# A change to a kernel

A Trainium2 kernel in Tile for eight cores. Each change is traced through the code before it is run; then its result is given, and at the end why.

## The reference

~~~python
import numpy as np
import jax
import jax.numpy as jnp
def _softmax(x, axis=-1):
    return jax.nn.softmax(x, axis=axis)
def _gelu(x):
    return jax.nn.gelu(x, approximate=True)
def _silu(x):
    return jax.nn.silu(x)
def _sigmoid(x):
    return jax.nn.sigmoid(x)
def _layernorm(x, axis=-1, eps=1e-05):
    m = jnp.mean(x, axis=axis, keepdims=True)
    v = jnp.var(x, axis=axis, keepdims=True)
    return (x - m) / jnp.sqrt(v + eps)
def _scatter_add(tgt, idx, src, axis=0):
    return tgt.at[idx].add(src)
def _segment_sum(src, seg, n):
    return jax.ops.segment_sum(src, seg, n)
kernel_name = 'mk_seq_preln_d1_jaxref_r8_57d99f'
def setup_float32(seed: int=0):
    np.random.seed(seed)
    _w = jnp.asarray
    def _L0_attn_setup():
        import jax, jax.numpy as jnp
        import numpy as np
        D = 128
        HEAD_DIM = 64
        NHEADS = D // HEAD_DIM
        def _attention(x, wq_w, wq_b, wk_w, wk_b, wv_w, wv_b, wo_w, wo_b):
            B, S, _ = x.shape
            q = x @ wq_w.T + wq_b
            k = x @ wk_w.T + wk_b
            v = x @ wv_w.T + wv_b
            q = q.reshape(B, S, NHEADS, HEAD_DIM).transpose(0, 2, 1, 3)
            k = k.reshape(B, S, NHEADS, HEAD_DIM).transpose(0, 2, 1, 3)
            v = v.reshape(B, S, NHEADS, HEAD_DIM).transpose(0, 2, 1, 3)
            scale = jnp.sqrt(jnp.asarray(HEAD_DIM, dtype=x.dtype))
            logits = jnp.einsum('bhik,bhjk->bhij', q, k) / scale
            A = jax.nn.softmax(logits, axis=-1)
            preout = jnp.einsum('bhij,bhjd->bhid', A, v)
            preout = preout.transpose(0, 2, 1, 3).reshape(B, S, D)
            return preout @ wo_w.T + wo_b
        key = jax.random.key(0)
        ks = jax.random.split(key, 9)
        B, S = (4, 256)
        scale = 1.0 / np.sqrt(D)
        inp = {'x': jax.random.normal(ks[0], (B, S, D), dtype=jnp.float32)}
        names = ['wq', 'wk', 'wv', 'wo']
        for i, n in enumerate(names):
            inp[n + '_w'] = jax.random.normal(ks[1 + 2 * i], (D, D), dtype=jnp.float32) * scale
            inp[n + '_b'] = jax.random.normal(ks[2 + 2 * i], (D,), dtype=jnp.float32) * scale
        return inp
    _L0_attn_in = _L0_attn_setup()
    def _L0_ffn_setup():
        import jax, jax.numpy as jnp
        import numpy as np
        BLOCK = 16
        _GRID = jnp.array([0.0, 0.5, 1.0, 1.5, 2.0, 3.0, 4.0, 6.0], dtype=jnp.float32)
        _MID = jnp.array([0.25, 0.75, 1.25, 1.75, 2.5, 3.5, 5.0], dtype=jnp.float32)
        def fp4_quant_dequant(x):
            shape = x.shape
            xb = x.reshape(shape[:-1] + (shape[-1] // BLOCK, BLOCK))
            scale = jnp.max(jnp.abs(xb), axis=-1, keepdims=True) / 6.0
            scale = jnp.maximum(scale, jnp.float32(1e-12))
            xn = xb / scale
            idx = jnp.searchsorted(_MID, jnp.abs(xn))
            q = _GRID[idx] * jnp.sign(xn) * scale
            return q.reshape(shape)
        def fp4_linear(x, w):
            xq = fp4_quant_dequant(x)
            wq = fp4_quant_dequant(w)
            return jnp.einsum('bsk,nk->bsn', xq, wq)
        key = jax.random.key(0)
        k1, k2, k3, k4 = jax.random.split(key, 4)
        H, I = (128, 352)
        x = jax.random.normal(k1, (4, 512, H), dtype=jnp.float32)
        w_gate = jax.random.normal(k2, (I, H), dtype=jnp.float32) * 0.02
        w_up = jax.random.normal(k3, (I, H), dtype=jnp.float32) * 0.02
        w_down = jax.random.normal(k4, (H, I), dtype=jnp.float32) * 0.02
        return {'x': x, 'w_gate': w_gate, 'w_up': w_up, 'w_down': w_down}
    _L0_ffn_in = _L0_ffn_setup()
    _d = {'L0_attn_x': _L0_attn_in['x'], 'L0_attn_wq_w': _L0_attn_in['wq_w'], 'L0_attn_wq_b': _L0_attn_in['wq_b'], 'L0_attn_wk_w': _L0_attn_in['wk_w'], 'L0_attn_wk_b': _L0_attn_in['wk_b'], 'L0_attn_wv_w': _L0_attn_in['wv_w'], 'L0_attn_wv_b': _L0_attn_in['wv_b'], 'L0_attn_wo_w': _L0_attn_in['wo_w'], 'L0_attn_wo_b': _L0_attn_in['wo_b'], 'L0_ffn_w_gate': _L0_ffn_in['w_gate'], 'L0_ffn_w_up': _L0_ffn_in['w_up'], 'L0_ffn_w_down': _L0_ffn_in['w_down']}
    _x0 = _d['L0_attn_x']
    _d['L0_attn_x'] = jax.random.normal(jax.random.fold_in(jax.random.key(0), 1), (16, 512, 128), dtype=_x0.dtype)
    del _x0
    return _d
def reference_float32(L0_attn_x, L0_attn_wq_w, L0_attn_wq_b, L0_attn_wk_w, L0_attn_wk_b, L0_attn_wv_w, L0_attn_wv_b, L0_attn_wo_w, L0_attn_wo_b, L0_ffn_w_gate, L0_ffn_w_up, L0_ffn_w_down):
    def _L0_attn_ref(x, wq_w, wq_b, wk_w, wk_b, wv_w, wv_b, wo_w, wo_b):
        import jax, jax.numpy as jnp
        import numpy as np
        D = 128
        HEAD_DIM = 64
        NHEADS = D // HEAD_DIM
        def _attention(x, wq_w, wq_b, wk_w, wk_b, wv_w, wv_b, wo_w, wo_b):
            B, S, _ = x.shape
            q = x @ wq_w.T + wq_b
            k = x @ wk_w.T + wk_b
            v = x @ wv_w.T + wv_b
            q = q.reshape(B, S, NHEADS, HEAD_DIM).transpose(0, 2, 1, 3)
            k = k.reshape(B, S, NHEADS, HEAD_DIM).transpose(0, 2, 1, 3)
            v = v.reshape(B, S, NHEADS, HEAD_DIM).transpose(0, 2, 1, 3)
            scale = jnp.sqrt(jnp.asarray(HEAD_DIM, dtype=x.dtype))
            logits = jnp.einsum('bhik,bhjk->bhij', q, k) / scale
            A = jax.nn.softmax(logits, axis=-1)
            preout = jnp.einsum('bhij,bhjd->bhid', A, v)
            preout = preout.transpose(0, 2, 1, 3).reshape(B, S, D)
            return preout @ wo_w.T + wo_b
        return _attention(x, wq_w, wq_b, wk_w, wk_b, wv_w, wv_b, wo_w, wo_b)
    def _L0_ffn_ref(x, w_gate, w_up, w_down):
        import jax, jax.numpy as jnp
        import numpy as np
        BLOCK = 16
        _GRID = jnp.array([0.0, 0.5, 1.0, 1.5, 2.0, 3.0, 4.0, 6.0], dtype=jnp.float32)
        _MID = jnp.array([0.25, 0.75, 1.25, 1.75, 2.5, 3.5, 5.0], dtype=jnp.float32)
        def fp4_quant_dequant(x):
            shape = x.shape
            xb = x.reshape(shape[:-1] + (shape[-1] // BLOCK, BLOCK))
            scale = jnp.max(jnp.abs(xb), axis=-1, keepdims=True) / 6.0
            scale = jnp.maximum(scale, jnp.float32(1e-12))
            xn = xb / scale
            idx = jnp.searchsorted(_MID, jnp.abs(xn))
            q = _GRID[idx] * jnp.sign(xn) * scale
            return q.reshape(shape)
        def fp4_linear(x, w):
            xq = fp4_quant_dequant(x)
            wq = fp4_quant_dequant(w)
            return jnp.einsum('bsk,nk->bsn', xq, wq)
        gate = fp4_linear(x, w_gate)
        y = fp4_linear(x, w_up)
        h = jax.nn.silu(gate) * y
        return fp4_linear(h, w_down)
    x = L0_attn_x
    x = x + _L0_attn_ref(_layernorm(x, axis=-1), L0_attn_wq_w, L0_attn_wq_b, L0_attn_wk_w, L0_attn_wk_b, L0_attn_wv_w, L0_attn_wv_b, L0_attn_wo_w, L0_attn_wo_b)
    x = x + _L0_ffn_ref(_layernorm(x, axis=-1), L0_ffn_w_gate, L0_ffn_w_up, L0_ffn_w_down)
    return x
_drawn_inputs = setup_float32
def setup_float32(seed=0):
    import zlib
    import numpy as np
    out = dict(_drawn_inputs(seed))
    spreads = {}
    factors = {'L0_attn_wq_b': 5.414,
     'L0_attn_wk_b': 8.0,
     'L0_ffn_w_gate': 5.815,
     'L0_ffn_w_up': 5.686,
     'L0_ffn_w_down': 5.723}
    for name, (base, spread) in spreads.items():
        noise = np.random.default_rng([zlib.crc32(name.encode()), seed]).standard_normal(out[name].shape)
        drawn = base * np.exp(spread * noise) if base else spread * noise
        out[name] = jnp.asarray(drawn.astype(out[name].dtype))
    for name, factor in factors.items():
        out[name] = (out[name] * factor).astype(out[name].dtype)
    return out
def setup_inputs():
    return {k: jnp.asarray(v).astype(jnp.bfloat16) for k, v in setup_float32(0).items()}
def reference(**inputs):
    out = reference_float32(**{k: v.astype(jnp.float32) for k, v in inputs.items()})
    return jax.tree.map(lambda v: v.astype(jnp.bfloat16), out)
~~~

## The kernel

This version passes the check below.

~~~python
import concourse.tile as tile
import concourse.bass as bass
from concourse import mybir
F32, F16, BF16 = mybir.dt.float32, mybir.dt.float16, mybir.dt.bfloat16
A = mybir.AluOpType
AF = mybir.ActivationFunctionType
AX = mybir.AxisListType
CORES = ("core_a", "core_b", "hbm")
ONE_DOWN = 1.0 - 2.0**-12
def input_shard_spec():
    return {
        "L0_attn_x": (CORES, None, None),
        "L0_ffn_w_gate": (CORES, None),
        "L0_ffn_w_up": (CORES, None),
        "L0_ffn_w_down": (("core_a", "core_b"), "hbm"),
    }
def kernel(tc, ins, outs):
    nc = tc.nc
    x_in = ins["L0_attn_x"]
    out = outs[0]
    V, S, G, T = nc.vector, nc.scalar, nc.gpsimd, nc.tensor
    from contextlib import ExitStack
    ctx = ExitStack()
    with ctx:
        cst = ctx.enter_context(tc.sbuf_pool(name="cst", bufs=1))
        wk = ctx.enter_context(tc.sbuf_pool(name="wk", bufs=3))
        ps = ctx.enter_context(tc.psum_pool(name="ps", bufs=2))
        def pt(tag, shape, dt, name):
            return ps.tile(shape, dt, name=name, tag=tag)
        x_sb = cst.tile([128, 2, 4, 128], BF16, name="x_sb")
        w_sb = {n: cst.tile([128, 128], BF16, name=n + "_sb") for n in ("wq", "wk", "wv", "wo")}
        bq = cst.tile([128, 1], BF16, name="bq")
        bk = cst.tile([128, 1], BF16, name="bk")
        bo = cst.tile([128, 1], BF16, name="bo")
        bv = cst.tile([128, 1], BF16, name="bv")
        wf = cst.tile([128, 176], BF16, name="wf")
        G.memset(wf[:], 0.0)
        def load_x(b, eng):
            eng.dma_start(out=x_sb[:, b], in_=x_in[b].rearrange("(p t) f -> p t f", t=4))
        def load_b(t, n, eng):
            with nc.allow_non_contiguous_dma(reason="small bias"):
                eng.dma_start(out=t[:], in_=ins[f"L0_attn_{n}_b"][:].rearrange("(d o) -> d o", o=1))
        load_x(0, nc.sync)
        load_x(1, nc.scalar)
        for n, e in (("wq", nc.sync), ("wk", nc.scalar), ("wv", nc.sync), ("wo", nc.scalar)):
            e.dma_start(out=w_sb[n][:], in_=ins[f"L0_attn_{n}_w"][:, :])
        load_b(bq, "wq", nc.sync)
        load_b(bk, "wk", nc.scalar)
        nc.sync.dma_start(out=wf[0:44, 0:128], in_=ins["L0_ffn_w_gate"][:, :])
        nc.scalar.dma_start(out=wf[44:88, 0:128], in_=ins["L0_ffn_w_up"][:, :])
        nc.sync.dma_start(out=wf[96:128, :], in_=ins["L0_ffn_w_down"][:, :])
        load_b(bv, "wv", nc.sync)
        load_b(bo, "wo", nc.sync)
        idb = cst.tile([128, 128], BF16, name="idb")
        idh = cst.tile([128, 128], F16, name="idh")
        cen = cst.tile([128, 128], BF16, name="cen")
        mhalf = cst.tile([128, 8], F32, name="mhalf")
        qT = cst.tile([128, 2, 2, 512], F16, name="qT")
        kT = cst.tile([128, 2, 2, 512], F16, name="kT")
        va = cst.tile([128, 2, 4, 2, 65], F16, name="va")
        mcz = cst.tile([128, 4, 4, 128], F16, name="mcz")
        hq = cst.tile([128, 8, 384], BF16, name="hq")
        wfq = cst.tile([128, 192], F16, name="wfq")
        V.memset(mhalf[:], -0.5)
        V.memset(qT[64:128].rearrange("p a b f -> p (a b f)").bitcast(F32), 0.0)
        G.memset(idb[:], 0.0)
        G.affine_select(out=idb[:], in_=idb[:], compare_op=A.not_equal, fill=1.0, base=0, pattern=[[-1, 128]], channel_multiplier=1)
        V.tensor_copy(out=idh[:], in_=idb[:])
        G.memset(kT[64:128].rearrange("p a b f -> p (a b f)").bitcast(F32), 0.0)
        G.memset(kT[64:65].rearrange("p a b f -> p (a b f)"), 1.0)
        G.memset(va[:, :, :, :, 64:65], 1.0)
        V.memset(mcz[:].rearrange("p a b f -> p (a b f)").bitcast(F32), 0.0)
        G.memset(cen[:], -1.0 / 128)
        G.affine_select(out=cen[:], in_=cen[:], compare_op=A.not_equal, fill=127.0 / 128, base=0, pattern=[[-1, 128]], channel_multiplier=1)
        G.memset(wfq[:, 176:192], 0.0)
        G.memset(hq[:].rearrange("p i (c j) -> p i c j", c=2)[:, :, :, 176:192], 0.0)
        bqs = cst.tile([128, 1], F32, name="bqs")
        bkf = cst.tile([128, 1], F32, name="bkf")
        bvf = cst.tile([128, 1], F32, name="bvf")
        bob = cst.tile([128, 128], BF16, name="bob")
        xn = cst.tile([128, 2, 4, 128], F16, name="xn")
        st = cst.tile([128, 8, 6], F32, name="st")
        mv = cst.tile([128, 8, 2], F32, name="mv")
        rs1 = cst.tile([128, 8], F32, name="rs1")
        def ln_stats(b):
            for t in range(4):
                i = b * 4 + t
                V.bn_stats(out=st[:, i, :], in_=x_sb[:, b, t, :])
                V.bn_aggr(out=mv[:, i, :], in_=st[:, i, :])
            sl = slice(b * 4, b * 4 + 4)
            V.tensor_scalar(out=rs1[:, sl], in0=mv[:, sl, 1], scalar1=1e-5, scalar2=None, op0=A.add)
            G.tensor_tensor(out=rs1[:, sl], in0=rs1[:, sl], in1=mhalf[:, sl], op=A.pow)
        def ln_norm(b):
            for t in range(4):
                i = b * 4 + t
                V.tensor_scalar(out=xn[:, b, t, :], in0=x_sb[:, b, t, :], scalar1=mv[:, i, 0:1], scalar2=rs1[:, i:i + 1],
                                op0=A.subtract, op1=A.mult)
        wT = {}
        def w_trans(n):
            p = pt("m", [128, 128], BF16, "p_wt")
            T.transpose(p[:], w_sb[n][:], idb[:])
            wT[n] = cst.tile([128, 128], BF16, name=n + "T")
            S.copy(out=wT[n][:], in_=p[:])
        xT = cst.tile([128, 2, 512], BF16, name="xT")
        xnT = cst.tile([128, 2, 512], F16, name="xnT")
        def x_trans(b):
            p = pt("m", [128, 4, 128], BF16, "p_xT")
            for t in range(4):
                T.transpose(p[:, t, :], x_sb[:, b, t, :], idb[:])
            S.copy(out=xT[:, b, :], in_=p[:].rearrange("p t f -> p (t f)"))
        def xn_trans(b):
            p = pt("m", [128, 4, 128], F16, "p_xnT")
            for t in range(4):
                T.transpose(p[:, t, :], xn[:, b, t, :], idh[:])
            V.tensor_copy(out=xnT[:, b, :], in_=p[:].rearrange("p t f -> p (t f)"))
        def qk(b):
            pq = pt("X", [128, 512], F32, "p_q")
            T.matmul(pq[:], lhsT=wT["wq"][:], rhs=xnT[:, b, :], start=True, stop=True)
            pk = pt("X", [128, 512], F32, "p_k")
            T.matmul(pk[:], lhsT=wT["wk"][:], rhs=xnT[:, b, :], start=True, stop=True)
            for h in range(2):
                hs = slice(h * 64, h * 64 + 64)
                S.activation(out=qT[0:64, b, h, :], in_=pq[hs, :], func=AF.Identity, scale=0.125, bias=bqs[hs, :])
                if b == 0:
                    V.tensor_scalar(out=kT[0:64, b, h, :], in0=pk[hs, :], scalar1=bkf[hs, :], scalar2=None, op0=A.add)
                else:
                    S.activation(out=kT[0:64, b, h, :], in_=pk[hs, :], func=AF.Identity, bias=bkf[hs, :])
        def vproj(b):
            pv = pt("o", [128, 4, 2, 64], F32, "p_v")
            for t in range(4):
                T.matmul(pv[:, t].rearrange("p h d -> p (h d)"), lhsT=xnT[:, b, t * 128:(t + 1) * 128], rhs=wT["wv"][:], start=True, stop=True)
            S.copy(out=va[:, b, :, :, 0:64], in_=pv[:])
        on = cst.tile([128, 2, 4, 128], F16, name="on")
        exs = {}
        state = {}
        def att_max(u):
            b, h = divmod(u, 2)
            for t in range(4):
                pl = pt("L", [128, 512], F32, "pl")
                T.matmul(pl[:], lhsT=qT[:, b, h, t * 128:(t + 1) * 128], rhs=kT[:, b, h, :], start=True, stop=True)
                V.tensor_reduce(out=mcz[:, u, t, 64:65], in_=pl[:], axis=AX.X, op=A.max, negate=True)
        def att_row(u):
            b, h = divmod(u, 2)
            pr = pt("m", [128, 512], F16, "p_mr")
            for t in range(4):
                T.transpose(pr[:, t * 128:(t + 1) * 128], mcz[:, u, t, :], idh[:])
            V.tensor_copy(out=qT[64:65, b, h, :], in_=pr[64:65, :])
        def att_exp(u):
            b, h = divmod(u, 2)
            ex = wk.tile([128, 4, 512], F16, name="ex")
            exs[u] = ex
            for t in range(4):
                pe = pt("X", [128, 512], F32, "pe")
                T.matmul(pe[:], lhsT=kT[:, b, h, t * 128:(t + 1) * 128], rhs=qT[:, b, h, :], start=True, stop=True)
                state["exp"] = S.activation(out=ex[:, t, :], in_=pe[:], func=AF.Exp)
        def att_out(u):
            b, h = divmod(u, 2)
            ex = exs[u]
            po = pt("o", [128, 4, 65], F32, "p_o")
            for t in range(4):
                for j in range(4):
                    T.matmul(po[:, t, :], lhsT=ex[:, j, t * 128:(t + 1) * 128], rhs=va[:, b, j, h, :], start=(j == 0), stop=(j == 3))
            ri = wk.tile([128, 4, 1], F32, name="ri")
            V.reciprocal(out=ri[:], in_=po[:, :, 64:65])
            V.tensor_tensor(out=on[:, b, :, h * 64:h * 64 + 64], in0=po[:, :, 0:64], in1=ri[:].broadcast_to([128, 4, 64]), op=A.mult)
        wr = cst.tile([128, 8, 184], F16, name="wr")
        wsend = cst.tile([128, 184], F16, name="wsend")
        wdC = cst.tile([128, 4, 32], F16, name="wdC")
        def quant_w():
            v = wf[:].rearrange("p (b k) -> p b k", k=16)
            am = wk.tile([128, 11, 1], F32, name="amw")
            V.tensor_reduce(out=am[:, :, 0], in_=v, axis=AX.X, op=A.max, apply_absolute_value=True)
            s = wk.tile([128, 11, 1], F32, name="sw")
            V.tensor_scalar(out=s[:], in0=am[:], scalar1=1.0 / 6, scalar2=1e-12, op0=A.mult, op1=A.max)
            iv = wk.tile([128, 11, 1], F32, name="ivw")
            V.reciprocal(out=iv[:], in_=s[:])
            xv = wk.tile([128, 176], F32, name="xvw")
            V.scalar_tensor_tensor(out=xv[:].rearrange("p (b k) -> p b k", k=16), in0=v, scalar=ONE_DOWN,
                                   in1=iv[:].broadcast_to([128, 11, 16]), op0=A.mult, op1=A.mult)
            fp4_round(xv[:], 176, s[:].broadcast_to([128, 11, 16]), wfq[:, 0:176].rearrange("p (b k) -> p b k", k=16), "w")
            p = pt("m", [128, 3, 128], F16, "p_w")
            T.transpose(p[:, 0, :], wfq[:, 0:128], idh[:])
            T.transpose(p[0:64, 1, :], wfq[:, 128:192], idh[:])
            T.transpose(p[64:128, 1, :], wfq[:, 0:64], idh[:])
            T.transpose(p[:, 2, :], wfq[:, 64:192], idh[:])
            V.tensor_copy(out=wsend[:, 0:88], in_=p[:, 0, 0:88])
            V.tensor_copy(out=wsend[:, 88:184].rearrange("p (a n) -> p a n", a=3), in_=p[:, :, 96:128])
        def send_w():
            with tc.collective(replica_groups=[list(range(8))], shared_outs=[wr[:]], sems=1) as cc:
                (recv,) = cc.sems
                inc = cc.remote_dma_broadcast_einops(wr[:], wsend[:], remote_sem=recv, repeat="R p f -> S p R f")
                cc.wait_inc(recv, 16, acquire=[wr[:]])
            G.tensor_copy(out=wdC[0:64], in_=wr[0:64, 0::2, 120:152])
            G.tensor_copy(out=wdC[64:128], in_=wr[64:128, 1::2, 120:152])
        def fp4_round(xnv, n, s_b, dst, tag):
            E = wk.tile([128, n], BF16, name="E" + tag)
            S.activation(out=E[:], in_=xnv, func=AF.Abs, scale=512.0)
            V.tensor_scalar(out=E[:], in0=E[:], scalar1=640.0, scalar2=None, op0=A.max)
            t = wk.tile([128, n], F16, name="t" + tag)
            V.tensor_tensor(out=t[:], in0=xnv, in1=E[:], op=A.add)
            q = wk.tile([128, n], BF16, name="q" + tag)
            V.tensor_tensor(out=q[:], in0=t[:], in1=E[:], op=A.subtract)
            G.tensor_tensor(out=dst, in0=q[:].rearrange("p (b k) -> p b k", k=16), in1=s_b, op=A.mult)
        onT = cst.tile([128, 2, 512], F16, name="onT")
        xqT = cst.tile([128, 2, 512], F16, name="xqT")
        woh = cst.tile([128, 128], F16, name="woh")
        wol = cst.tile([128, 128], F16, name="wol")
        y = cst.tile([128, 2, 4, 128], BF16, name="y")
        NOSYNC = mybir.DependencyInfo(mybir.DependencyClass.NoSync, mybir.DependencyReason.DATA)
        rs2s = {}
        def wo_center():
            p = pt("m", [128, 128], F32, "p_woc")
            T.matmul(p[:], lhsT=w_sb["wo"][:], rhs=cen[:], start=True, stop=True)
            S.copy(out=woh[:], in_=p[:])
            V.tensor_tensor(out=wol[:], in0=p[:], in1=woh[:], op=A.subtract)
        def ln2(b):
            p = pt("m", [128, 4, 128], F16, "p_onT")
            for t in range(4):
                T.transpose(p[:, t, :], on[:, b, t, :], idh[:])
            S.activation(out=onT[:, b, :], in_=p[:].rearrange("p t f -> p (t f)"), func=AF.Identity, bias=bvf[:])
            px = pt("o", [128, 4, 128], F32, "p_x1")
            for t in range(4):
                ts_ = slice(t * 128, (t + 1) * 128)
                T.matmul(px[:, t, :], lhsT=xT[:, b, ts_], rhs=cen[:], start=True, stop=False)
                T.matmul(px[:, t, :], lhsT=bob[:], rhs=cen[:], start=False, stop=False)
                T.matmul(px[:, t, :], lhsT=onT[:, b, ts_], rhs=wol[:], start=False, stop=False)
                T.matmul(px[:, t, :], lhsT=onT[:, b, ts_], rhs=woh[:], start=False, stop=True)
            ss = wk.tile([128, 4], F32, name="ss")
            junk = wk.tile([128, 128], F16, name="junk")
            for t in range(4):
                S.activation(out=junk[:], in_=px[:, t, :], func=AF.Square, accum_out=ss[:, t:t + 1])
            va2 = wk.tile([128, 4], F32, name="va2")
            G.tensor_scalar(out=va2[:], in0=ss[:], scalar1=1.0 / 128, scalar2=1e-5, op0=A.mult, op1=A.add)
            rs2 = wk.tile([128, 4], F32, name="rs2")
            rs2s[b] = rs2
            G.tensor_tensor(out=rs2[:], in0=va2[:], in1=mhalf[:, 0:4], op=A.pow)
            am = wk.tile([128, 4, 8], F32, name="amx")
            V.tensor_reduce(out=am[:], in_=px[:].rearrange("p t (b k) -> p t b k", k=16), axis=AX.X, op=A.max, apply_absolute_value=True)
            sd = wk.tile([128, 4, 1], F32, name="sd")
            V.scalar_tensor_tensor(out=sd[:, :, 0], in0=va2[:], scalar=1e-12, in1=rs2[:], op0=A.mult, op1=A.mult)
            s = wk.tile([128, 4, 8], F32, name="sx")
            V.scalar_tensor_tensor(out=s[:], in0=am[:], scalar=1.0 / 6, in1=sd[:].broadcast_to([128, 4, 8]), op0=A.mult, op1=A.max)
            iv = wk.tile([128, 32, 1], F32, name="ivx")
            s32 = s[:].rearrange("p t (b o) -> p (t b) o", o=1)
            V.reciprocal(out=iv[:], in_=s32)
            xv = wk.tile([128, 512], F32, name="xvx")
            V.tensor_tensor(out=xv[:].rearrange("p (b k) -> p b k", k=16), in0=px[:].rearrange("p t (b k) -> p (t b) k", k=16),
                            in1=iv[:].broadcast_to([128, 32, 16]), op=A.mult)
            xq = wk.tile([128, 4, 128], F16, name="xq")
            fp4_round(xv[:], 512, s32.broadcast_to([128, 32, 16]), xq[:].rearrange("p t (b k) -> p (t b) k", k=16), "x")
            p = pt("m", [128, 4, 128], F16, "p_xqT")
            for t in range(4):
                T.transpose(p[:, t, :], xq[:, t, :], idh[:])
            V.tensor_copy(out=xqT[:, b, :], in_=p[:].rearrange("p t f -> p (t f)"))
        def ffn_up(b, ts):
            n = len(ts)
            hh = wk.tile([128, 704], F32, name="hh")
            for u, t in enumerate(ts):
                lt = xqT[:, b, t * 128:(t + 1) * 128]
                pg = pt("L", [128, 352], F32, "pg")
                T.matmul(pg[:], lhsT=lt, rhs=wr[:, :, 0:44], start=True, stop=True)
                pu = pt("X", [128, 352], F32, "pu")
                T.matmul(pu[:], lhsT=lt, rhs=wr[:, :, 44:88], start=True, stop=True)
                sg = wk.tile([128, 352], F32, name="sg")
                si = S.activation(out=sg[:], in_=pg[:], func=AF.Silu, scale=rs2s[b][:, t:t + 1])
                tc.add_manual_dep(si.ins, state["exp"].ins.name, NOSYNC, reason="exp before silu")
                V.scalar_tensor_tensor(out=hh[:, u * 352:(u + 1) * 352], in0=pu[:], scalar=rs2s[b][:, t:t + 1], in1=sg[:], op0=A.mult, op1=A.mult)
            N = 352 * n
            hv = hh[:, 0:N].rearrange("p (b k) -> p b k", k=16)
            am = wk.tile([128, 44, 1], F32, name="amh")
            V.tensor_reduce(out=am[:, 0:22 * n, 0], in_=hv, axis=AX.X, op=A.max, apply_absolute_value=True)
            s = wk.tile([128, 44, 1], F32, name="sh")
            V.tensor_scalar(out=s[:, 0:22 * n], in0=am[:, 0:22 * n], scalar1=1.0 / 6, scalar2=1e-12, op0=A.mult, op1=A.max)
            iv = wk.tile([128, 44, 1], F32, name="ivh")
            V.reciprocal(out=iv[:, 0:22 * n], in_=s[:, 0:22 * n])
            xv = wk.tile([128, 704], F32, name="xvh")
            V.tensor_tensor(out=xv[:, 0:N].rearrange("p (b k) -> p b k", k=16), in0=hv, in1=iv[:, 0:22 * n].broadcast_to([128, 22 * n, 16]), op=A.mult)
            E = wk.tile([128, 704], BF16, name="Eh")
            S.activation(out=E[:, 0:N], in_=xv[:, 0:N], func=AF.Abs, scale=512.0)
            V.tensor_scalar(out=E[:, 0:N], in0=E[:, 0:N], scalar1=640.0, scalar2=None, op0=A.max)
            tt = wk.tile([128, 704], F16, name="th")
            V.tensor_tensor(out=tt[:, 0:N], in0=xv[:, 0:N], in1=E[:, 0:N], op=A.add)
            q = wk.tile([128, 704], BF16, name="qh")
            V.tensor_tensor(out=q[:, 0:N], in0=tt[:, 0:N], in1=E[:, 0:N], op=A.subtract)
            for u, t in enumerate(ts):
                G.tensor_tensor(out=hq[:, b * 4 + t].rearrange("p (c j) -> p c j", c=2)[:, :, 0:176].rearrange("p c (b k) -> p c b k", k=16),
                                in0=q[:, u * 352:(u + 1) * 352].rearrange("p (c b k) -> p c b k", c=2, k=16),
                                in1=s[:, u * 22:(u + 1) * 22, :].rearrange("p (c b) o -> p c b o", c=2).broadcast_to([128, 2, 11, 16]), op=A.mult)
        def ffn_down(b, ts):
            for t in ts:
                hrow = hq[:, b * 4 + t]
                ph = pt("m", [128, 3, 128], BF16, "p_hT")
                for c in range(3):
                    T.transpose(ph[:, c, :], hrow[:, c * 128:(c + 1) * 128], idb[:])
                hT = wk.tile([128, 3, 128], BF16, name="hT")
                S.copy(out=hT[:], in_=ph[:])
                py = pt("o", [128, 128], F32, "p_y")
                T.matmul(py[:], lhsT=idb[:], rhs=x_sb[:, b, t, :], start=True, stop=False)
                T.matmul(py[:], lhsT=bob[:], rhs=idb[:], start=False, stop=False)
                T.matmul(py[:], lhsT=onT[:, b, t * 128:(t + 1) * 128], rhs=wT["wo"][:], start=False, stop=False)
                T.matmul(py[:], lhsT=hT[:, 0, :], rhs=wr[:, 0::2, 88:120], start=False, stop=False)
                T.matmul(py[:], lhsT=hT[:, 1, :], rhs=wdC[:].rearrange("p a n -> p (a n)"), start=False, stop=False)
                T.matmul(py[:], lhsT=hT[:, 2, :], rhs=wr[:, 1::2, 152:184], start=False, stop=True)
                S.copy(out=y[:, b, t, :], in_=py[:])
        ln_stats(0)
        ln_stats(1)
        w_trans("wq")
        w_trans("wk")
        w_trans("wv")
        V.tensor_scalar(out=bqs[:], in0=bq[:], scalar1=0.125, scalar2=None, op0=A.mult)
        V.tensor_copy(out=bkf[:], in_=bk[:])
        ln_norm(0)
        xn_trans(0)
        qk(0)
        vproj(0)
        ln_norm(1)
        xn_trans(1)
        att_max(0)
        att_row(0)
        quant_w()
        send_w()
        att_max(1)
        qk(1)
        att_exp(0)
        vproj(1)
        att_row(1)
        att_max(2)
        x_trans(0)
        w_trans("wo")
        V.tensor_copy(out=bvf[:], in_=bv[:])
        V.tensor_copy(out=bob[:], in_=bo[:].broadcast_to([128, 128]))
        wo_center()
        att_exp(1)
        att_out(0)
        att_row(2)
        att_max(3)
        x_trans(1)
        att_exp(2)
        att_out(1)
        att_row(3)
        ln2(0)
        att_out(2)
        att_exp(3)
        att_out(3)
        pieces = [(0, (0, 1)), (0, (2, 3)), (1, (0, 1)), (1, (2, 3))]
        ya = [cst.tile([128, 8, 128 * len(ts)], BF16, name=f"ya{i}") for i, (b, ts) in enumerate(pieces)]
        with tc.collective(replica_groups=[list(range(8))], shared_outs=[t[:] for t in ya], sems=len(pieces)) as cc:
            recvs = cc.sems
            def gather(i):
                b, ts = pieces[i]
                cc.remote_dma_broadcast_einops(ya[i][:], y[:, b, ts[0]:ts[-1] + 1, :].rearrange("p t f -> p (t f)"), remote_sem=recvs[i], repeat="R p f -> S p R f")
            ffn_up(0, (0, 1))
            ln2(1)
            ffn_up(0, (2, 3))
            ffn_down(0, (0, 1))
            gather(0)
            ffn_up(1, (0, 1))
            ffn_down(0, (2, 3))
            gather(1)
            ffn_up(1, (2, 3))
            ffn_down(1, (0, 1))
            gather(2)
            ffn_down(1, (2, 3))
            gather(3)
            for i, (b, ts) in enumerate(pieces):
                cc.wait_inc(recvs[i], 16, acquire=[ya[i][:]])
        ov = out[:, :, :].rearrange("(r b) (p t) f -> b p r t f", b=2, t=4)
        for i, (b, ts) in enumerate(pieces):
            nc.sync.dma_start(out=ov[b][:, :, ts[0]:ts[-1] + 1, :].rearrange("p r t f -> p r (t f)"), in_=ya[i][:])
~~~

## The check

Each version is built for the chip and then run in the instruction-level simulator with its race detector on. The run must end, and the outputs must be finite and agree with the reference within bounds. A version can fail by a data race, a semaphore race, a deadlock, NaN or inf, wrong values, a read of memory that it has not written, or a refusal by the build. The simulator fills memory that was never written with NaN and refuses most reads of bytes that still belong to an earlier tile. Tile gives a tile its slot at its first write; tiles of one tag take their slots in the order in which the code first writes them, while other ready work may be reordered; a deadlock over slots is found when the kernel is built.

## Change 1, to the kernel above

~~~diff
--- before.py
+++ after.py
@@ -7,6 +7,7 @@
 AX = mybir.AxisListType
 CORES = ("core_a", "core_b", "hbm")
 ONE_DOWN = 1.0 - 2.0**-12
+ONES16 = 0.007826805114746094
 def input_shard_spec():
     return {
         "L0_attn_x": (CORES, None, None),
@@ -25,8 +26,9 @@
         cst = ctx.enter_context(tc.sbuf_pool(name="cst", bufs=1))
         wk = ctx.enter_context(tc.sbuf_pool(name="wk", bufs=3))
         ps = ctx.enter_context(tc.psum_pool(name="ps", bufs=2))
+        ps1 = ctx.enter_context(tc.psum_pool(name="ps1", bufs=1))
         def pt(tag, shape, dt, name):
-            return ps.tile(shape, dt, name=name, tag=tag)
+            return (ps1 if tag in ("m", "t") else ps).tile(shape, dt, name=name, tag=tag)
         x_sb = cst.tile([128, 2, 4, 128], BF16, name="x_sb")
         w_sb = {n: cst.tile([128, 128], BF16, name=n + "_sb") for n in ("wq", "wk", "wv", "wo")}
         bq = cst.tile([128, 1], BF16, name="bq")
@@ -34,7 +36,6 @@
         bo = cst.tile([128, 1], BF16, name="bo")
         bv = cst.tile([128, 1], BF16, name="bv")
         wf = cst.tile([128, 176], BF16, name="wf")
-        G.memset(wf[:], 0.0)
         def load_x(b, eng):
             eng.dma_start(out=x_sb[:, b], in_=x_in[b].rearrange("(p t) f -> p t f", t=4))
         def load_b(t, n, eng):
@@ -64,16 +65,18 @@
         V.memset(mhalf[:], -0.5)
         V.memset(qT[64:128].rearrange("p a b f -> p (a b f)").bitcast(F32), 0.0)
         G.memset(idb[:], 0.0)
+        G.memset(kT[64:128].rearrange("p a b f -> p (a b f)").bitcast(F32), 0.0)
         G.affine_select(out=idb[:], in_=idb[:], compare_op=A.not_equal, fill=1.0, base=0, pattern=[[-1, 128]], channel_multiplier=1)
-        V.tensor_copy(out=idh[:], in_=idb[:])
-        G.memset(kT[64:128].rearrange("p a b f -> p (a b f)").bitcast(F32), 0.0)
-        G.memset(kT[64:65].rearrange("p a b f -> p (a b f)"), 1.0)
-        G.memset(va[:, :, :, :, 64:65], 1.0)
         V.memset(mcz[:].rearrange("p a b f -> p (a b f)").bitcast(F32), 0.0)
-        G.memset(cen[:], -1.0 / 128)
-        G.affine_select(out=cen[:], in_=cen[:], compare_op=A.not_equal, fill=127.0 / 128, base=0, pattern=[[-1, 128]], channel_multiplier=1)
-        G.memset(wfq[:, 176:192], 0.0)
-        G.memset(hq[:].rearrange("p i (c j) -> p i c j", c=2)[:, :, :, 176:192], 0.0)
+        V.memset(wf[:], 0.0)
+        G.memset(kT[64:65].rearrange("p a b f -> p (a b f)").bitcast(F32), ONES16)
+        S.copy(out=idh[:], in_=idb[:])
+        def late_consts():
+            G.memset(va[:, :, :, :, 64:65], 1.0)
+            G.memset(wfq[:, 176:192], 0.0)
+            G.memset(cen[:], -1.0 / 128)
+            G.affine_select(out=cen[:], in_=cen[:], compare_op=A.not_equal, fill=127.0 / 128, base=0, pattern=[[-1, 128]], channel_multiplier=1)
+            G.memset(hq[:].rearrange("p i (c j) -> p i c j", c=2)[:, :, :, 176:192], 0.0)
         bqs = cst.tile([128, 1], F32, name="bqs")
         bkf = cst.tile([128, 1], F32, name="bkf")
         bvf = cst.tile([128, 1], F32, name="bvf")
@@ -97,14 +100,14 @@
                                 op0=A.subtract, op1=A.mult)
         wT = {}
         def w_trans(n):
-            p = pt("m", [128, 128], BF16, "p_wt")
+            p = pt("t", [128, 128], BF16, "p_wt")
             T.transpose(p[:], w_sb[n][:], idb[:])
             wT[n] = cst.tile([128, 128], BF16, name=n + "T")
             S.copy(out=wT[n][:], in_=p[:])
         xT = cst.tile([128, 2, 512], BF16, name="xT")
         xnT = cst.tile([128, 2, 512], F16, name="xnT")
         def x_trans(b):
-            p = pt("m", [128, 4, 128], BF16, "p_xT")
+            p = pt("t", [128, 4, 128], BF16, "p_xT")
             for t in range(4):
                 T.transpose(p[:, t, :], x_sb[:, b, t, :], idb[:])
             S.copy(out=xT[:, b, :], in_=p[:].rearrange("p t f -> p (t f)"))
@@ -178,7 +181,7 @@
             V.scalar_tensor_tensor(out=xv[:].rearrange("p (b k) -> p b k", k=16), in0=v, scalar=ONE_DOWN,
                                    in1=iv[:].broadcast_to([128, 11, 16]), op0=A.mult, op1=A.mult)
             fp4_round(xv[:], 176, s[:].broadcast_to([128, 11, 16]), wfq[:, 0:176].rearrange("p (b k) -> p b k", k=16), "w")
-            p = pt("m", [128, 3, 128], F16, "p_w")
+            p = pt("t", [128, 3, 128], F16, "p_w")
             T.transpose(p[:, 0, :], wfq[:, 0:128], idh[:])
             T.transpose(p[0:64, 1, :], wfq[:, 128:192], idh[:])
             T.transpose(p[64:128, 1, :], wfq[:, 0:64], idh[:])
@@ -209,12 +212,12 @@
         NOSYNC = mybir.DependencyInfo(mybir.DependencyClass.NoSync, mybir.DependencyReason.DATA)
         rs2s = {}
         def wo_center():
-            p = pt("m", [128, 128], F32, "p_woc")
+            p = pt("t", [128, 128], F32, "p_woc")
             T.matmul(p[:], lhsT=w_sb["wo"][:], rhs=cen[:], start=True, stop=True)
             S.copy(out=woh[:], in_=p[:])
             V.tensor_tensor(out=wol[:], in0=p[:], in1=woh[:], op=A.subtract)
         def ln2(b):
-            p = pt("m", [128, 4, 128], F16, "p_onT")
+            p = pt("t", [128, 4, 128], F16, "p_onT")
             for t in range(4):
                 T.transpose(p[:, t, :], on[:, b, t, :], idh[:])
             S.activation(out=onT[:, b, :], in_=p[:].rearrange("p t f -> p (t f)"), func=AF.Identity, bias=bvf[:])
@@ -225,17 +228,19 @@
                 T.matmul(px[:, t, :], lhsT=bob[:], rhs=cen[:], start=False, stop=False)
                 T.matmul(px[:, t, :], lhsT=onT[:, b, ts_], rhs=wol[:], start=False, stop=False)
                 T.matmul(px[:, t, :], lhsT=onT[:, b, ts_], rhs=woh[:], start=False, stop=True)
+            xc = wk.tile([128, 4, 128], F32, name="xc")
+            S.copy(out=xc[:], in_=px[:])
             ss = wk.tile([128, 4], F32, name="ss")
             junk = wk.tile([128, 128], F16, name="junk")
             for t in range(4):
-                S.activation(out=junk[:], in_=px[:, t, :], func=AF.Square, accum_out=ss[:, t:t + 1])
+                S.activation(out=junk[:], in_=xc[:, t, :], func=AF.Square, accum_out=ss[:, t:t + 1])
             va2 = wk.tile([128, 4], F32, name="va2")
             G.tensor_scalar(out=va2[:], in0=ss[:], scalar1=1.0 / 128, scalar2=1e-5, op0=A.mult, op1=A.add)
             rs2 = wk.tile([128, 4], F32, name="rs2")
             rs2s[b] = rs2
             G.tensor_tensor(out=rs2[:], in0=va2[:], in1=mhalf[:, 0:4], op=A.pow)
             am = wk.tile([128, 4, 8], F32, name="amx")
-            V.tensor_reduce(out=am[:], in_=px[:].rearrange("p t (b k) -> p t b k", k=16), axis=AX.X, op=A.max, apply_absolute_value=True)
+            V.tensor_reduce(out=am[:], in_=xc[:].rearrange("p t (b k) -> p t b k", k=16), axis=AX.X, op=A.max, apply_absolute_value=True)
             sd = wk.tile([128, 4, 1], F32, name="sd")
             V.scalar_tensor_tensor(out=sd[:, :, 0], in0=va2[:], scalar=1e-12, in1=rs2[:], op0=A.mult, op1=A.mult)
             s = wk.tile([128, 4, 8], F32, name="sx")
@@ -244,15 +249,15 @@
             s32 = s[:].rearrange("p t (b o) -> p (t b) o", o=1)
             V.reciprocal(out=iv[:], in_=s32)
             xv = wk.tile([128, 512], F32, name="xvx")
-            V.tensor_tensor(out=xv[:].rearrange("p (b k) -> p b k", k=16), in0=px[:].rearrange("p t (b k) -> p (t b) k", k=16),
+            V.tensor_tensor(out=xv[:].rearrange("p (b k) -> p b k", k=16), in0=xc[:].rearrange("p t (b k) -> p (t b) k", k=16),
                             in1=iv[:].broadcast_to([128, 32, 16]), op=A.mult)
             xq = wk.tile([128, 4, 128], F16, name="xq")
             fp4_round(xv[:], 512, s32.broadcast_to([128, 32, 16]), xq[:].rearrange("p t (b k) -> p (t b) k", k=16), "x")
-            p = pt("m", [128, 4, 128], F16, "p_xqT")
+            p = pt("t", [128, 4, 128], F16, "p_xqT")
             for t in range(4):
                 T.transpose(p[:, t, :], xq[:, t, :], idh[:])
             V.tensor_copy(out=xqT[:, b, :], in_=p[:].rearrange("p t f -> p (t f)"))
-        def ffn_up(b, ts):
+        def ffn_up(b, ts, xeng=G, qeng=G):
             n = len(ts)
             hh = wk.tile([128, 704], F32, name="hh")
             for u, t in enumerate(ts):
@@ -274,7 +279,7 @@
             iv = wk.tile([128, 44, 1], F32, name="ivh")
             V.reciprocal(out=iv[:, 0:22 * n], in_=s[:, 0:22 * n])
             xv = wk.tile([128, 704], F32, name="xvh")
-            V.tensor_tensor(out=xv[:, 0:N].rearrange("p (b k) -> p b k", k=16), in0=hv, in1=iv[:, 0:22 * n].broadcast_to([128, 22 * n, 16]), op=A.mult)
+            xeng.tensor_tensor(out=xv[:, 0:N].rearrange("p (b k) -> p b k", k=16), in0=hv, in1=iv[:, 0:22 * n].broadcast_to([128, 22 * n, 16]), op=A.mult)
             E = wk.tile([128, 704], BF16, name="Eh")
             S.activation(out=E[:, 0:N], in_=xv[:, 0:N], func=AF.Abs, scale=512.0)
             V.tensor_scalar(out=E[:, 0:N], in0=E[:, 0:N], scalar1=640.0, scalar2=None, op0=A.max)
@@ -283,13 +288,13 @@
             q = wk.tile([128, 704], BF16, name="qh")
             V.tensor_tensor(out=q[:, 0:N], in0=tt[:, 0:N], in1=E[:, 0:N], op=A.subtract)
             for u, t in enumerate(ts):
-                G.tensor_tensor(out=hq[:, b * 4 + t].rearrange("p (c j) -> p c j", c=2)[:, :, 0:176].rearrange("p c (b k) -> p c b k", k=16),
+                qeng.tensor_tensor(out=hq[:, b * 4 + t].rearrange("p (c j) -> p c j", c=2)[:, :, 0:176].rearrange("p c (b k) -> p c b k", k=16),
                                 in0=q[:, u * 352:(u + 1) * 352].rearrange("p (c b k) -> p c b k", c=2, k=16),
                                 in1=s[:, u * 22:(u + 1) * 22, :].rearrange("p (c b) o -> p c b o", c=2).broadcast_to([128, 2, 11, 16]), op=A.mult)
         def ffn_down(b, ts):
             for t in ts:
                 hrow = hq[:, b * 4 + t]
-                ph = pt("m", [128, 3, 128], BF16, "p_hT")
+                ph = pt("mt"[t % 2], [128, 3, 128], BF16, "p_hT")
                 for c in range(3):
                     T.transpose(ph[:, c, :], hrow[:, c * 128:(c + 1) * 128], idb[:])
                 hT = wk.tile([128, 3, 128], BF16, name="hT")
@@ -303,42 +308,43 @@
                 T.matmul(py[:], lhsT=hT[:, 2, :], rhs=wr[:, 1::2, 152:184], start=False, stop=True)
                 S.copy(out=y[:, b, t, :], in_=py[:])
         ln_stats(0)
-        ln_stats(1)
         w_trans("wq")
         w_trans("wk")
-        w_trans("wv")
         V.tensor_scalar(out=bqs[:], in0=bq[:], scalar1=0.125, scalar2=None, op0=A.mult)
         V.tensor_copy(out=bkf[:], in_=bk[:])
         ln_norm(0)
         xn_trans(0)
+        ln_stats(1)
         qk(0)
+        w_trans("wv")
+        late_consts()
         vproj(0)
         ln_norm(1)
-        xn_trans(1)
         att_max(0)
+        quant_w()
         att_row(0)
-        quant_w()
         send_w()
         att_max(1)
+        xn_trans(1)
+        att_exp(0)
+        x_trans(0)
+        att_row(1)
         qk(1)
-        att_exp(0)
         vproj(1)
-        att_row(1)
-        att_max(2)
-        x_trans(0)
         w_trans("wo")
         V.tensor_copy(out=bvf[:], in_=bv[:])
         V.tensor_copy(out=bob[:], in_=bo[:].broadcast_to([128, 128]))
         wo_center()
+        x_trans(1)
+        att_out(0)
         att_exp(1)
-        att_out(0)
+        att_out(1)
+        ln2(0)
+        att_max(2)
         att_row(2)
         att_max(3)
-        x_trans(1)
         att_exp(2)
-        att_out(1)
         att_row(3)
-        ln2(0)
         att_out(2)
         att_exp(3)
         att_out(3)
@@ -357,10 +363,12 @@
             ffn_up(1, (0, 1))
             ffn_down(0, (2, 3))
             gather(1)
-            ffn_up(1, (2, 3))
+            ffn_up(1, (2,), V, V)
             ffn_down(1, (0, 1))
             gather(2)
-            ffn_down(1, (2, 3))
+            ffn_up(1, (3,), V, V)
+            ffn_down(1, (2,))
+            ffn_down(1, (3,))
             gather(3)
             for i, (b, ts) in enumerate(pieces):
                 cc.wait_inc(recvs[i], 16, acquire=[ya[i][:]])
~~~

### Trace

1. The diff, in order.
 - `ONES16` is a new constant.
 - `ps1`, a PSUM pool with `bufs=1`, takes tags "m" and "t"; "X", "o" and "L" stay in `ps` with 2.
 - `G.memset(wf[:], 0.0)` is removed from below the `wf` tile, above the loads.
 - Constants: the `kT` zeroing moves up; the `kT[64:65]` fill becomes F32; `V.memset(wf[:], 0.0)` appears after the `mcz` memset; `idh` is copied by ScalarE; `va`, `wfq`, `cen` and `hq` fills move into `late_consts()`.
 - `w_trans`, `x_trans`, `p_w`, `p_woc`, `p_onT` and `p_xqT` go to tag "t"; `p_hT` alternates "m" and "t".
 - `ln2` gains `xc`, an SBUF copy of `px`.
 - `ffn_up` gets `xeng` and `qeng`.
 - The call order changes, and the last up piece is split into t=2 and t=3.

2. PSUM space. Tags "X", "o" and "L" take 2 banks each, 6 in all; "m" and "t" take 1 each. The sum is 8 of 8 banks. The largest tiles are `[128, 512]` F32, 2048 bytes, one bank. It fits.

3. `ONES16`. Two fp16 ones make the word 0x3C003C00. The exponent field is 120, so 2^-7 = 0.0078125; the mantissa is 15360/8388608 = 0.0018310546875. The product is 0.0078125 × 1.0018310546875 = 0.007826805114746094, the constant. The view covers 2×2×512 fp16 = 1024 words on partition 64. The zeroing of `kT[64:128]` stands earlier in the code, so the ones come second. Row 64 holds ones.

4. The `wf` memset. Question: what does `wf` hold when `quant_w` reads it? Before the change, the lines ran: `G.memset(wf[:], 0.0)`, then `nc.sync.dma_start(out=wf[0:44, 0:128], ...)`, `nc.scalar.dma_start(out=wf[44:88, 0:128], ...)` and `nc.sync.dma_start(out=wf[96:128, :], ...)`. The memset padded rows 88 to 95 and columns 128 to 175 of the gate and up rows, and the loads then filled the rest.

 The diff moves only the memset. Its new line follows `V.memset(mcz...)`, in the constants block, which stands after `load_b(bo, "wo", nc.sync)` and so after all three loads. No hunk touches the loads. Tile tracks write after write on `wf` in the order of the code, so the VectorE memset waits for the three DMAs and then writes zero over all 128 × 176 elements. There is no race; the later writer wins, and it is the memset. No further line writes `wf` before `quant_w` reads `v = wf[:]...`.

5. Following the zeros. `am` = 0; `s` = max(0, 1e-12) = 1e-12; `iv` = 1e12, finite; `xv` = 0 × ONE_DOWN × 1e12 = 0. In `fp4_round`, E = max(0, 640) = 640, t = 640, q = 0, so `wfq[:, 0:176]` = 0. Columns 176 to 191 are zero from `late_consts`. `wsend` is zero on every core, hence `wr` and `wdC` are zero.

 In `ffn_up`, `pg` and `pu` are 0, silu(0) × 0 = 0, `hh` = 0, `s` = 1e-12, `xv` = 0, `hq` = 0. In `ffn_down`, the last three matmuls add 0. The output is x plus attention, without the FFN: finite, no NaN.

6. Size of the loss. The gate and up weights have spread about 0.02 × 5.8 = 0.115 over 128 normalised inputs, so gate and up have a deviation near 1.3. Their silu product is of order 0.8; times 0.02 × 5.723 over 352 terms, the FFN term is of order 1 to 2 per element, as large as x itself. That exceeds any sensible tolerance.

7. Does a build or slot fault come first? Tag "t" with one slot, first trips: `p_wt` of wq, then wk, each emptied by `S.copy` at once; then wv, then `p_w`, emptied by two VectorE copies; then `p_xT` for b=0, wo, `p_woc`, `p_xT` for b=1, `p_onT` of `ln2(0)`, `p_xqT`. `p_onT` needs `on[:, 0]`, written by `att_out(0)` and `att_out(1)`, both earlier in code. Its reader is the `onT` activation, before `p_xqT` is written. Tag "m": `p_xnT`, `p_mr` for u=0, `p_xnT` for b=1, `p_mr` for 1, 2, 3, then `p_hT` for even t. Each tile's inputs come from earlier code and its reader follows. No cycle forms.

8. The moved order. `att_row(0)` reads `mcz[:, 0]` from `att_max(0)`. `att_exp(0)` needs `qT[64:65]` of u=0, written in `att_row(0)`. `att_max(2)` needs `qk(1)`, which precedes it. `att_exp(1)` follows `att_row(1)`; `att_exp(3)` follows `att_row(3)`. `ln2(0)` needs `bob`, `bvf`, `wol`, `cen` and `xT[:, 0]`, all written above it. `late_consts` runs before `quant_w`, `wo_center`, `att_out` and `ffn_down`, so `wfq`, `cen`, `va` column 64 and `hq` padding are written before use. `idh` precedes `xn_trans(0)`. The "ex" tag has 3 slots and 4 users; `ex` of u=3 waits for `att_out(0)`, long earlier.

9. Operands. GpSimd as `xeng` reads `hh` and `iv` and writes `xv`, all SBUF; the Trainium skill's page on PSUM bars GpSimd from PSUM only, and none is touched. `xc` is SBUF, 2048 bytes × 3 slots = 6 KiB, far from the limit. For `ffn_up(1, (2,), V, V)`, n = 1, N = 352, 22 blocks and u = 0, so `hq[:, 6]` is written; the next call writes `hq[:, 7]`. `ffn_down(1, (3,))` fills `y[:, 1, 3]` before `gather(3)`. All indices hold.

10. Weighing. Slots, PSUM banks, the packed ones and the new orders hold. The `wf` memset behind its loads is certain on every schedule, since program order fixes the last writer. It raises no error in the simulator: every byte is written and every access ordered. The forecast is a finished run whose outputs lack the FFN term and fail the comparison.

Verdict before the run: it gives wrong values (chance of passing: 3 in 100).

### Result

The version gave wrong values.

~~~text
AssertionError: relative error 9.167412e-01 > 2e-2
assert 0.9167411912727631 < 0.02
~~~

## Trying a fix

Steps 4 and 5 found it: `V.memset(wf[:], 0.0)` follows the three loads into `wf`, so the FFN term vanishes; the relative error 0.9167 against the bound 0.02 fits step 6. The padding needs zeros before the loads; VectorE can write them there, keeping GpSimd relieved.

~~~diff
--- before.py
+++ after.py
@@ -37,4 +37,5 @@
         bv = cst.tile([128, 1], BF16, name="bv")
         wf = cst.tile([128, 176], BF16, name="wf")
+        V.memset(wf[:], 0.0)
         def load_x(b, eng):
             eng.dma_start(out=x_sb[:, b], in_=x_in[b].rearrange("(p t) f -> p t f", t=4))
@@ -69,5 +70,4 @@
         G.affine_select(out=idb[:], in_=idb[:], compare_op=A.not_equal, fill=1.0, base=0, pattern=[[-1, 128]], channel_multiplier=1)
         V.memset(mcz[:].rearrange("p a b f -> p (a b f)").bitcast(F32), 0.0)
-        V.memset(wf[:], 0.0)
         G.memset(kT[64:65].rearrange("p a b f -> p (a b f)").bitcast(F32), ONES16)
         S.copy(out=idh[:], in_=idb[:])
~~~

The three loads into `wf` now come after the memset in code order and wait for it, so rows 0 to 87 and 96 to 127 keep their weights while the padding stays zero. No tile, slot or bank is added. The zero weights could have hidden a wrong value in the split `ffn_up(1, (2,), V, V)` path, but its indices check out in step 9. That leaves a small risk. Chance of passing: 93 in 100.

The patched version passed the check.

The run confirms that zeroing `wf` before its three loads restores the values, and that the rest of the change, run together with this patch, passes; no hunk is proven alone, and the patched version was not run on a chip. The patch cures the fault. It gives up the loads' freedom to start without waiting for a memset. `G.memset(wf[:], 0.0)` at the same place would also mend it, but puts the fill back on GpSimd.

## Why change 1 failed

The deciding rule comes from Tile's dependency tracking: writes to the same bytes keep their order in the code, so the last one there decides what a later read finds. A chip would be harmed too, because the same ordered program erases the weights there; not run on one.

The trace in hindsight. The forecast was right, by the true cause. Steps 4 and 5 decided it, and both hold. The size in step 6, "as large as x itself", is likely low: if the check is a norm ratio and the FFN term is uncorrelated with the rest, the ratio in the message means an FFN term about 2.3 times as large as x plus attention. The verdict does not turn on it. Recounted: 6 + 1 + 1 = 8 banks in step 2; 15360/8388608 = 0.0018310546875 in step 3; 0.116 × 11.3 = 1.3 in step 6; `hq[:, 6]` in step 9. The pass of the patched version settles the doubts of steps 2, 3, 7, 8 and 9 for the simulator, since tags, `ONES16` and the new order stand there unchanged. Step 9 called the space "far from the limit" without a sum; that it fits is covered by the pass too.

To carry over. When a change moves a memset that pads a partly loaded tile, check that it still stands before every load whose bytes it covers; behind such a load it is properly ordered and silently erases the data. A memset that covers only bytes no load writes may stand on either side of the loads.
